# A change to a kernel

A Trainium2 kernel in Tile for eight cores. Each change is traced through the code before it is run; then its result is given, and at the end why.

## The inputs

From the reference program:

~~~python
kernel_name = 'mk_conv_preact_d4_conv_nchw32_r4_824ed0'
~~~

The reference program's inputs, by name, type and shape, before any split over the cores:

~~~text
x: bfloat16 [16, 32, 64, 64]
L0_conv_weights_r: bfloat16 [4, 32, 32, 8, 16]
L0_conv_weights_i: bfloat16 [4, 32, 32, 8, 16]
L1_conv_gain: bfloat16 [1, 6]
L2_conv_weight: bfloat16 [32, 32, 5, 5]
L3_conv_weights: bfloat16 [32, 32, 64, 64]
~~~

## The kernel

This version passes the check below. Parts that the changes do not touch are left out, as marked.

~~~python
import numpy as np
import ml_dtypes
from concourse import mybir
from concourse.libnrt import PhysicalAddress, get_dma_mask_from_physical, logical_to_physical_core_id
BF = mybir.dt.bfloat16
FP = mybir.dt.float32
ALU = mybir.AluOpType
ACT = mybir.ActivationFunctionType
AX = mybir.AxisListType
GROUPS = [list(range(8))]
ALL = ("core_a", "core_b", "hbm")
def input_shard_spec():
    return {
        "x": (ALL, None, None, None),
        "L0_conv_weights_r": (None, None, None, None, ALL),
        "L0_conv_weights_i": (None, None, None, None, ALL),
        "L3_conv_weights": (ALL, None, None, None),
    }
def make_consts():
    C, F = {}, {}
    n = np.arange(64)
    th = 2*np.pi*np.outer(n, n)/64
    cos, sin = np.cos(th), np.sin(th)
    e2 = np.eye(2)
    kxs = list(range(14)) + list(range(50, 64))
    def fwd(halves, extra, order, dc):
        blk = {"r": cos, "-r": -cos, "i": -sin, "-i": sin}
        cols = []
        for a in range(2):
            for k in zip(*halves):
                for kk in k:
                    cols += [blk[order[a][0]][kk], blk[order[a][1]][kk]]
        if extra is not None:
            for a in range(2):
                cols += [blk[order[a][0]][extra], blk[order[a][1]][extra]]
        m = np.array(cols).T
        w = m.shape[1] + (2 if dc else 0)
        out = np.zeros((2, 64, 2, w))
        for p in range(2):
            out[p, :, p, :m.shape[1]] = m
            if dc:
                out[p, :, p, -1] = 0.5
                out[1-p, :, p, -1] = -0.5
        return out.reshape(128, 2*w)
# ... lines 45 to 60 left out
    def fin(cr, ci):
        K = cr.shape[0]
        out = np.zeros((2, 2, 2, 2, K, 2, 64))
        for gb in range(2):
            for p in range(2):
                out[0, gb, gb, p, :, p] = cr
                out[1, gb, gb, p, :, p] = ci
        return np.concatenate(list(out.reshape(4, 4*K, 128)), 1)
# ... lines 69 to 90 left out
    C["sob"] = np.tile(np.concatenate([sm, df], 1)/32, (2, 1))
# ... lines 92 to 119 left out
    P, NB = 8, 6
# ... lines 121 to 130 left out
    F["mw"] = np.repeat(np.tile(np.transpose(wk, (2, 0, 1)), (8, 1, 1)), 2, 0).reshape(128, 48)
    F["hf"] = np.repeat(np.tile(0.5*hk.T, (8, 1)), 2, 0)
# ... lines 133 to 135 left out
    F["bm"] = np.tile(np.eye(2), (64, 1))
    F["avf"] = np.full((128, 128), 1/8192)
    C["b2n"] = -np.sqrt(8)*C["b2"]
    F["sob1"] = np.tile(-C["sob"].sum(0, keepdims=True), (128, 1))
    return C, F
FIRST = ("f0", "avg", "c0", "s0", "c0z", "on0", "fk", "ones")
SECOND = ("k1", "k2", "ident", "e0r", "e0i", "g0")
def kernel(tc, ins, outs):
    nc = tc.nc
    x, out = ins["x"], outs[0]
    C, F = make_consts()
    V, S, T, G = nc.vector, nc.scalar, nc.tensor, nc.gpsimd
    with tc.sbuf_pool(name="sb", bufs=1) as sb, \
# ... lines 149 to 151 left out
        mm, tp = T.matmul, T.transpose
        pid = nc.partition_id()
        def ps():
            return pp.tile([128, 512], FP, name="ps", tag="ps")
        def psb():
            return pp.tile([128, 1024], BF, name="ps", tag="ps")
        def psk():
            return pk.tile([128, 512], FP, name="pk", tag="pk")
        turn = [0]
        def evac(o, i):
            turn[0] += 1
            if turn[0] % 2:
                V.tensor_copy(o, i)
            else:
                S.copy(o, i)
        x0 = sb.tile([128, 16, 2, 64], BF, name="x0")
# ... lines 168 to 171 left out
        K = {}
        def load_consts(names, tag, eng):
# ... lines 174 to 180 left out
            t = sb.tile([128, arr.shape[1]], BF, name="cs_" + tag)
# ... lines 182 to 189 left out
        ft = sb.tile([128, fp.shape[1]], FP, name="cs_f")
        nc.sync.dma_start(out=ft[:], in_=fd[:, :])
        Q, MW, HF, GM, SG = ft[:, 0:128], ft[:, 128:176], ft[:, 176:184], ft[:, 184:200], ft[:, 200:201]
        SOB1 = ft[:, 332:460]
        BM, AVF, SG2 = ft[:, 201:203], ft[:, 203:331], ft[:, 331:332]
        W0 = sb.tile([128, 2, 2, 32, 16], BF, name="W0")
# ... lines 196 to 202 left out
        Wk = sb.tile([128, 32, 2, 64], BF, name="Wk")
# ... lines 204 to 209 left out
        V2 = sb.tile([128, 32, 8, 5], BF, name="V2")
        G.memset(V2[:], 0.0)
        gn = sb.tile([128, 6], BF, name="gn")
        nc.sync.dma_start(out=gn[:], in_=ins["L1_conv_gain"][0:1, :].to_broadcast([128, 6]))
        def late_loads():
            load_consts(tuple(n for n in C if n not in FIRST + SECOND), "c", nc.scalar)
            cw = ins["L2_conv_weight"].rearrange("o c u v -> c o (u v)")
            for hr in range(4):
                nc.scalar.dma_start(
                    out=V2[32 * hr:32 * hr + 32, :, hr:hr + 5, :].rearrange("c o u v -> c o (u v)"), in_=cw)
        wu = sb.tile([128, 512], BF, name="wu")
        V.memset(wu[:], 0.0)
        wq = sb.tile([128, 1], FP, name="wq")
        S.activation(wq[:], wu[:, 0:1], ACT.Sqrt)
        def busy(n):
            p = psk()
            for _ in range(n):
                mm(p[:], lhsT=wu[:, 0:128], rhs=wu[:], start=True, stop=True)
        W0c = sb.tile([128, 14, 2, 2, 32], BF, name="W0c")
        KB = sb.tile([128, 16, 8, 2, 2, 8, 4], BF, name="KB", tag="big")
        KN = sb.tile([128, 8, 2, 2, 8, 4], BF, name="KN")
# ... lines 231 to 234 left out
        def relay0():
            for bd, lo, n in ((0, 0, 6), (1, 6, 8)):
                o = W0c[:, lo:lo + n].rearrange("p k y v o -> p v o k y")
                i = W0[:, bd, :, :, 0:2 * n].rearrange("p v o (k y) -> p v o k y", y=2)
                V.tensor_scalar(o[:, 0], i[:, 0], SG, None, ALU.mult)
                V.tensor_copy(o[:, 1], i[:, 1])
        Ks = sb.tile([128, 8, 17, 8, 4], BF, name="Ks")
        G.memset(Ks[64:128, :, 16].rearrange("p s w o -> p s (w o)"), 0.0)
        X3 = sb.tile([128, 8, 2, 17, 8], BF, name="X3")
        G.memset(X3[64:128, :, :, 16], 0.0)
        kturn = [0]
        def kevac(o, i, eng):
            kturn[0] += 1
            if eng == "V" or (eng is None and kturn[0] % 2):
                V.tensor_copy(o, i)
            else:
                S.copy(o, i)
        YK = sb.tile([128, 2, 132, 32], BF, name="YK", tag="k17")
        def kgen():
# ... lines 254 to 259 left out
            for kp in range(17):
                p = psk()
                m = 128 if kp < 16 else 64
                for a in range(2):
                    for i, n in ((0, "k1"), (1, "k2")):
                        col = 64 * i + 4 * kp if kp < 16 else 128 + 2 * i
                        mm(p[0:m, a * 128:(a + 1) * 128], lhsT=YK[:, a, col:col + m // 32].rearrange("p k c -> p (k c)"),
                           rhs=K[n], start=i == 0, stop=i == 1)
# ... lines 268 to 272 left out
        kit = kgen()
        next(kit)
        def ksteps(n, eng=None):
            for _ in range(n):
                kit.send(eng)
        def a2a(dst, src):
            with tc.collective(replica_groups=GROUPS, shared_outs=[dst[:]], sems=1) as cc:
                (recv,) = cc.sems
                cc.remote_dma_broadcast_einops(dst[:], src[:], remote_sem=recv, rearrange="R p S f -> S p R f")
                cc.wait_inc(recv, 16, acquire=[dst[:]])
        def rstd(name, mean, e2, n, eps=1e-5):
            v = sb.tile([128, n], FP, name=name + "_v")
            V.tensor_tensor(v[:], mean, mean, ALU.mult)
            V.scalar_tensor_tensor(v[:], e2, eps, v[:], ALU.add, ALU.subtract)
            r = sb.tile([128, n], FP, name=name + "_r")
            S.activation(r[:], v[:], ACT.Sqrt)
            V.reciprocal(r[:], r[:])
            return r
        bw = lambda t: t.rearrange("p g (b w) -> p g b w", b=2)
        out_r = {}
        def rstd_c(name, ms):
            t = sb.tile([128, 4, 16], FP, name=name + "_t")
            V.tensor_tensor(t[:].rearrange("p (k b) g -> p k b g", k=2), ms[:].rearrange("p (k g b) -> p k b g", g=16, b=2),
                            GM.unsqueeze(1).unsqueeze(1).to_broadcast([128, 2, 2, 16]), ALU.mult)
            yield
            s = sb.tile([128, 4], FP, name=name + "_sel")
            V.tensor_reduce(s[:], t[:], AX.X, ALU.add)
            yield
            out_r[name] = rstd(name, s[:, 0:2], s[:, 2:4], 2)
        def stats_w(name, xt, sq):
            p = ps()
            for k, t in enumerate((xt, sq)):
                for hb in range(16):
                    mm(p[:, 2 * k:2 * k + 2], lhsT=t[:, 4 * hb:4 * hb + 4].rearrange("p h c -> p (h c)"),
                             rhs=K["on2"], start=hb == 0, stop=hb == 15)
            s = sb.tile([128, 4], FP, name=name + "_s")
            V.tensor_copy(s[:], p[:, 0:4])
            p2 = ps()
            mm(p2[:, 0:4], lhsT=Q, rhs=s[:], start=True, stop=True)
            ms = sb.tile([128, 4], FP, name=name + "_ms")
            V.tensor_copy(ms[:], p2[:, 0:4])
            return ms
        def stats1(p, xt, sq, gs):
            for k, t in enumerate((xt, sq)):
                for g in gs:
                    mm(p[:, 16 * k + g:16 * k + g + 1], lhsT=t[:, g], rhs=K["ones"], start=True, stop=True)
        x0f = x0[:].rearrange("p g b w -> p g (b w)")
        busy(10)
        sq0 = sb.tile([128, 16, 128], BF, name="sq0", tag="sq")
        Y0 = sb.tile([128, 114, 32], BF, name="Y0", tag="Y")
        pst = ps()
        def fwd(Y, xt, f, w, gs, eng):
            for g in gs:
                p = ps()
                mm(p[:, 0:2 * w], lhsT=xt[:, g], rhs=f, start=True, stop=True)
                o, i = Y[:, :, 2 * g:2 * g + 2].rearrange("p k c -> p c k"), p[:, 0:2 * w].rearrange("p (c k) -> p c k", c=2)
                if eng[g] == "V":
                    V.tensor_copy(o, i)
                else:
                    S.copy(o, i)
        def stat_mm(k, t):
            tv = bw(t)
            for a in range(8):
                mm(pst[:, k * 256:(k + 1) * 256].rearrange("p (g b w) -> p g b w", g=16, b=2), lhsT=K["avg"],
                   rhs=tv[:, :, :, 8 * a:8 * a + 8], start=a == 0, stop=a == 7)
        e0 = "SVSVSSVSVSVSVSVS"
        V.tensor_tensor(sq0[:, 0:8], x0f[:, 0:8], x0f[:, 0:8], ALU.mult)
        fwd(Y0, x0f, K["f0"], 114, range(0, 8), e0)
        V.tensor_tensor(sq0[:, 8:16], x0f[:, 8:16], x0f[:, 8:16], ALU.mult)
        stat_mm(0, x0f)
        stat_mm(1, sq0[:])
        fwd(Y0, x0f, K["f0"], 114, range(8, 14), e0)
        ms0 = sb.tile([128, 64], FP, name="ms0")
        V.tensor_reduce(ms0[:], pst[:].rearrange("p (k w) -> p k w", w=8), AX.X, ALU.add)
        c0 = rstd_c("n0", ms0)
        next(c0)
        fwd(Y0, x0f, K["f0"], 114, range(14, 16), e0)
        for _ in c0:
            pass
        r0 = out_r["n0"]
        X0 = sb.tile([128, 8, 2, 14, 2], BF, name="X0")
        p = ps()
        pv = p[:, 0:448].rearrange("p (k b y) -> p k b y", b=2, y=16)
        def lhs(Y, col, n):
            return Y[:, col:col + n].rearrange("p k c -> p (k c)")
        for kp in range(14):
            o = pv[:, kp]
            if kp == 0:
                mm(o[0:64], lhsT=lhs(Y0, 0, 2), rhs=K["c0z"], start=True, stop=False)
                mm(o[0:64], lhsT=lhs(Y0, 112, 2), rhs=K["on0"], start=False, stop=False)
                mm(o[0:64], lhsT=lhs(Y0, 56, 2), rhs=K["s0"], start=False, stop=True)
                mm(o[64:128], lhsT=lhs(Y0, 2, 2), rhs=K["c0"], start=True, stop=False)
                mm(o[64:128], lhsT=lhs(Y0, 58, 2), rhs=K["s0"], start=False, stop=True)
            else:
                mm(o, lhsT=lhs(Y0, 4 * kp, 4), rhs=K["c0"], start=True, stop=False)
                mm(o, lhsT=lhs(Y0, 56 + 4 * kp, 4), rhs=K["s0"], start=False, stop=True)
        for b in range(2):
            V.tensor_scalar(X0[:, :, b].rearrange("p s k y -> p k s y"),
                            pv[:, :, b].rearrange("p k (s y) -> p k s y", y=2), r0[:, b:b + 1], None, ALU.mult)
        X0r = sb.tile([128, 8, 56], BF, name="X0r")
        a2a(X0r, X0[:].rearrange("p s b k y -> p s (b k y)"))
        ksteps(2)
        relay0()
        ksteps(10)
        late_loads()
        busy(1)
        xr = X0r[:].rearrange("p r (b k y) -> p (r b) k y", k=14, y=2)
        p = ps()
        pv0 = p[:, 0:448].rearrange("p (k y r) -> p k y r", k=14, y=2)
        w0v = W0c[:].rearrange("p k y v o -> p k y (v o)")
        for kp in range(14):
            for y in range(2):
                for hf in range(2):
                    lo = 64 * hf
                    mm(pv0[lo:lo + 64, kp, y],
                             lhsT=w0v[lo:lo + 64, kp, y],
                             rhs=xr[lo:lo + 64, :, kp, y], start=True, stop=True)
        P0 = sb.tile([128, 8, 2, 2, 14], BF, name="P0")
        for y in range(2):
            evac(P0[:, :, y].rearrange("p s b k -> p k s b"), pv0[:, :, y].rearrange("p k (s b) -> p k s b", b=2))
        D0 = sb.tile([128, 8, 56], BF, name="D0")
        a2a(D0, P0[:].rearrange("p s y b k -> p s (y b k)"))
        ksteps(12)
        busy(2)
        d0v = D0[:].rearrange("p r (z k) -> p (r z) k", k=14)
        T0 = sb.tile([32, 2, 32, 2, 14], BF, name="T0")
        t0w = T0[:].rearrange("p r o a k -> p a (r o) k")
        for k0 in range(0, 14, 7):
            p = psb()
            for kp in range(k0, k0 + 7):
                tp(p[0:32, (kp - k0) * 128:(kp - k0 + 1) * 128], d0v[:, :, kp], K["ident"])
# ... lines 404 to 406 left out
        Vs = sb.tile([112, 8, 2, 128], BF, name="Vs")
        t0f = T0[:].rearrange("p r o a k -> p r (o a k)")
        for q0 in range(0, 8, 2):
            p = ps()
            for j in range(2):
                for r, e in ((0, "e0r"), (1, "e0i")):
# ... lines 413 to 415 left out
        x1 = sb.tile([128, 16, 128], BF, name="x1")
        x0q = x0[:].rearrange("p (q a) b w -> p a q w b", a=2)
        x1q = x1[:].rearrange("p (q a) (w b) -> p a q w b", a=2, b=2)
        pst = ps()
        sq1 = sb.tile([128, 16, 128], BF, name="sq1", tag="sq")
        for gb in range(2):
            for qh in range(2):
                p = ps()
                for r in range(2):
                    mm(p[:], lhsT=K["g0"][0:112, (2 * r + gb) * 128:(2 * r + gb + 1) * 128],
                             rhs=Vs[:, 4 * qh:4 * qh + 4, r], start=r == 0, stop=r == 1)
                V.tensor_tensor(x1q[:, gb, 4 * qh:4 * qh + 4], p[:].rearrange("p (q w b) -> p q w b", b=2, w=64),
                                x0q[:, gb, 4 * qh:4 * qh + 4], ALU.add)
                gs = slice(8 * qh + gb, 8 * qh + gb + 7, 2)
                S.activation(sq1[:, gs], x1[:, gs], ACT.Square)
                if (gb, qh) != (0, 0):
                    stats1(pst, x1, sq1, last)
                ksteps(2, "S")
                last = range(8 * qh + gb, 8 * qh + gb + 7, 2)
        busy(1)
        stats1(pst, x1, sq1, last)
        ksteps(4, "S")
        mt = sb.tile([128, 6, 8], FP, name="mt")
        V.tensor_tensor(mt[:], MW.rearrange("p (n k) -> p n k", k=8), gn[:].unsqueeze(2).to_broadcast([128, 6, 8]), ALU.mult)
        m0 = sb.tile([128, 8], FP, name="m0")
        V.tensor_reduce(m0[:], mt[:].rearrange("p n k -> p k n"), AX.X, ALU.add)
        V.tensor_scalar(m0[:], m0[:], 0.0, None, ALU.max)
        m1 = sb.tile([128, 8], FP, name="m1")
        V.tensor_tensor(m1[:], m0[:], HF, ALU.mult)
        sm1 = sb.tile([128, 2, 16, 2], FP, name="sm1")
        V.tensor_tensor(sm1[:], pst[:, 0:32].rearrange("p (k g) -> p k g", k=2).unsqueeze(3).to_broadcast([128, 2, 16, 2]),
                        BM.unsqueeze(1).unsqueeze(1).to_broadcast([128, 2, 16, 2]), ALU.mult)
        p = ps()
        mm(p[:, 0:64], lhsT=AVF, rhs=sm1[:].rearrange("p k g b -> p (k g b)"), start=True, stop=True)
        ms1 = sb.tile([128, 64], FP, name="ms1")
        V.tensor_copy(ms1[:], p[:, 0:64])
        r1 = rstd("n1", ms1[:, 0:32], ms1[:, 32:64], 32)
        x1n = sb.tile([128, 16, 128], BF, name="x1n")
        wbv = lambda t, g, n: t[:, g:g + n].rearrange("p g (w b) -> p g w b", b=2)
        gb4 = lambda t, g, n: t[:, 2 * g:2 * g + 2 * n].rearrange("p (g b) -> p g b", b=2).unsqueeze(2).to_broadcast([128, n, 64, 2])
        def norm_v(g, n):
            V.tensor_tensor(wbv(x1n, g, n), wbv(x1, g, n), gb4(r1[:], g, n), ALU.mult)
        def norm_s(g):
            for b in range(2):
                k = 2 * g + b
                S.activation(x1n[:, g, b::2], x1[:, g, b::2], ACT.Copy, scale=r1[:, k:k + 1])
        pe = ps()
        norm_v(0, 2)
        norm_v(2, 2)
# ... lines 465 to 468 left out
            norm_s(g)
        mrb = sb.tile([128, 16, 2], FP, name="mrb")
        V.tensor_tensor(mrb[:], ms1[:, 0:32].rearrange("p (g b) -> p g b", b=2), r1[:].rearrange("p (g b) -> p g b", b=2), ALU.mult)
        V.tensor_tensor(mrb[:], mrb[:], BM.unsqueeze(1).to_broadcast([128, 16, 2]), ALU.mult)
        mrs = sb.tile([128, 1], FP, name="mrs")
        V.tensor_reduce(mrs[:], mrb[:].rearrange("p g b -> p (g b)"), AX.X, ALU.add)
        mrg = sb.tile([128, 16], FP, name="mrg")
        V.tensor_reduce(mrg[:], mrb[:], AX.X, ALU.add)
        mrh = sb.tile([128, 2, 16], BF, name="mrh")
        V.tensor_copy(mrh[:, 0], mrg[:])
        V.tensor_tensor(mrh[:, 1], mrg[:], mrh[:, 0], ALU.subtract)
        for n, g in enumerate((0, 1, 2, 3, 13, 4, 5, 6, 7, 14, 8, 9, 10, 15, 11, 12)):
            mm(pe[:, 0:128], lhsT=x1n[:, g], rhs=K["sob"], start=n == 0, stop=n == 15)
        xm = sb.tile([128, 128], BF, name="xm")
        V.scalar_tensor_tensor(xm[:], SOB1, mrs[:], pe[:, 0:128], ALU.mult, ALU.add)
        p = psk()
        mm(p[:, 0:64], lhsT=K["dw"], rhs=xm[:, 0:64], start=True, stop=True)
        mm(p[:, 64:128], lhsT=K["sw"], rhs=xm[:, 64:128], start=True, stop=True)
        p1 = []
        for g0 in range(0, 16, 4):
            q = ps()
            for j in range(4):
                mm(q[:, 128 * j:128 * j + 128], lhsT=x1n[:, g0 + j], rhs=K["b1"], start=True, stop=True)
            p1.append(q)
        A1 = sb.tile([128, 32, 64], BF, name="A1", tag="t1")
        def a1(k):
            S.copy(A1[:, 8 * k:8 * k + 8].rearrange("p c h -> p (c h)"), p1[k][:])
        ed = sb.tile([128, 128], FP, name="ed")
        S.activation(ed[:], p[:, 0:128], ACT.Square)
        a1(0)
        e2 = sb.tile([128, 64], FP, name="e2")
        V.scalar_tensor_tensor(e2[:], ed[:, 0:64], 1e-6, ed[:, 64:128], ALU.add, ALU.add)
        S.activation(e2[:], e2[:], ACT.Sqrt)
        a1(1)
        a1(2)
        a1(3)
        Sr = sb.tile([128, 8], FP, name="Sr")
        V.tensor_reduce(Sr[:], e2[:].rearrange("p (t a) -> p t a", a=8), AX.X, ALU.add)
        Srb = sb.tile([128, 8], BF, name="Srb")
        V.tensor_copy(Srb[:], Sr[:])
        Sx = sb.tile([128, 8, 8], BF, name="Sx")
        V.tensor_tensor(Sx[:], Srb[:].unsqueeze(2).to_broadcast([128, 8, 8]),
                        K["wtm"].unsqueeze(1).to_broadcast([128, 8, 8]), ALU.mult)
        p = psk()
        mm(p[:, 0:64], lhsT=K["bones"], rhs=Sx[:].rearrange("p a b -> p (a b)"), start=True, stop=True)
        mm(p[:, 64:72], lhsT=K["pavg"], rhs=Srb[:], start=True, stop=True)
        p2 = []
        A2 = sb.tile([128, 32, 64], BF, name="A2", tag="t2")
        for k in range(4):
            q = ps()
            mm(q[:], lhsT=K["b2"], rhs=A1[:, 8 * k:8 * k + 8], start=True, stop=False)
            for i in range(2):
                mm(q[:].rearrange("p (g z k) -> p g z k", g=4, k=8)[:, :, :, 0], lhsT=K["b2n"],
                   rhs=mrh[:, i, 4 * k:4 * k + 4].unsqueeze(2).to_broadcast([128, 4, 16]), start=False, stop=i == 1)
            p2.append(q)
        mx = sb.tile([128, 4], FP, name="mx")
        V.tensor_reduce(mx[:, 0:1], p[:, 0:64], AX.X, ALU.max)
        V.tensor_reduce(mx[:, 1:2], p[:, 0:64], AX.X, ALU.min)
        V.scalar_tensor_tensor(mx[:, 2:3], mx[:, 0:1], 1e-6, mx[:, 1:2], ALU.add, ALU.subtract)
        V.reciprocal(mx[:, 3:4], mx[:, 2:3])
        ee = sb.tile([128, 8], FP, name="ee")
        V.tensor_scalar(ee[:], p[:, 64:72], mx[:, 1:2], mx[:, 3:4], ALU.subtract, ALU.mult)
        Gm = sb.tile([128, 8, 8], FP, name="Gm")
        V.tensor_tensor(Gm[:], ee[:].unsqueeze(2).to_broadcast([128, 8, 8]), m1[:].unsqueeze(1).to_broadcast([128, 8, 8]), ALU.mult)
        V.tensor_tensor(Gm[:], Gm[:], m0[:].unsqueeze(1).to_broadcast([128, 8, 8]), ALU.add)
        gmf = Gm[:].rearrange("p a b -> p (a b)").unsqueeze(1).to_broadcast([128, 8, 64])
        for k in range(4):
            V.tensor_tensor(A2[:, 8 * k:8 * k + 8], p2[k][:].rearrange("p (c h) -> p c h", h=64), gmf, ALU.mult)
        A3 = sb.tile([128, 16, 128], BF, name="A3", tag="t3")
        for g0 in range(0, 16, 4):
            p = ps()
            for j in range(4):
                g = g0 + j
                mm(p[:, 128 * j:128 * j + 128], lhsT=A2[:, 2 * g:2 * g + 2].rearrange("p c h -> p (c h)"), rhs=K["b3"], start=True, stop=True)
            S.copy(A3[:, g0:g0 + 4].rearrange("p g m -> p (g m)"), p[:])
        sq2 = sb.tile([128, 64, 32], BF, name="sq2", tag="sq")
        x2 = sb.tile([128, 68, 32], BF, name="x2")
        for g0 in range(0, 16, 4):
            p = ps()
            for j in range(4):
                g = g0 + j
                mm(p[:, 128 * j:128 * j + 128], lhsT=A3[:, g], rhs=K["b4"], start=True, stop=False)
                mm(p[:, 128 * j:128 * j + 128], lhsT=x1[:, g], rhs=K["idp"], start=False, stop=True)
            (V.tensor_copy if g0 % 8 else S.copy)(x2[:, 1:65, 2 * g0:2 * g0 + 8].rearrange("p h (g c) -> p g h c", c=2),
                                                  p[:].rearrange("p (g h c) -> p g h c", g=4, c=2))
            xs = x2[:, 1:65, 2 * g0:2 * g0 + 8]
            V.tensor_tensor(sq2[:, :, 2 * g0:2 * g0 + 8], xs, xs, ALU.mult)
        for d, s_ in ((0, 2), (65, 63), (66, 62), (67, 3)):
            G.tensor_copy(x2[:, d], x2[:, s_])
        ms2 = stats_w("n2", x2[:, 1:65], sq2[:])
        ksteps(5, "S")
        r2 = rstd("n2", ms2[:, 0:2], ms2[:, 2:4], 2)
        nb2 = sb.tile([128, 2], FP, name="nb2")
        V.scalar_tensor_tensor(nb2[:], ms2[:, 0:2], -1.0, r2[:], ALU.mult, ALU.mult)
        X4 = sb.tile([128, 17, 68, 2], BF, name="X4")
        for i0 in range(0, 17, 3):
            n = min(3, 17 - i0)
            p = ps()
            for j in range(n):
                mm(p[:, 136 * j:136 * j + 136], lhsT=x2[:, 4 * (i0 + j):4 * (i0 + j) + 4].rearrange("p h c -> p (h c)"),
                         rhs=K["pad"], start=True, stop=True)
            pv = p[:, 0:136 * n].rearrange("p (i w b) -> p i w b", b=2, w=68)
            V.tensor_scalar(X4[:, i0:i0 + n, :, 0], pv[:, :, :, 0], r2[:, 0:1], nb2[:, 0:1], ALU.mult, ALU.add)
            S.activation(X4[:, i0:i0 + n, :, 1], pv[:, :, :, 1], ACT.Identity, bias=nb2[:, 1:2], scale=r2[:, 1:2])
        sq3 = sb.tile([128, 32, 64], BF, name="sq3", tag="sq")
        Kr = sb.tile([128, 8, 17, 8, 4], BF, name="Kr")
        Kx = sb.tile([128, 8, 17, 8, 4], BF, name="Kx")
        def k_exchange():
            a2a(Kr[:].rearrange("p r k w m -> p r (k w m)"), Ks[:].rearrange("p s k w a -> p s (k w a)"))
            for lo in range(0, 128, 64):
                for i in range(2):
                    nc.sync.dma_start(out=Kx[lo + 32 * i:lo + 32 * i + 32].rearrange("p r k w m -> p (r k w m)"),
                                      in_=Kr[lo + 32 - 32 * i:lo + 64 - 32 * i].rearrange("p r k w m -> p (r k w m)"))
        def krelay(v, k, n):
            src = Kx if v else Kr
            for hf in range(2):
                ph = slice(64 * hf, 64 * hf + 64)
                if k == 16:
                    if hf:
                        continue
                    o, i = KN[ph, :, hf, v].rearrange("p w r m -> p r w m"), src[ph, :, 16]
                else:
                    o = KB[ph, k:k + n, :, hf, v].rearrange("p k w r m -> p r (k w) m")
                    i = src[ph, :, k:k + n].rearrange("p r k w m -> p r (k w) m")
                if v:
                    V.tensor_scalar(o, i, SG2[ph], None, ALU.mult)
                else:
                    V.tensor_copy(o, i)
        x3 = sb.tile([128, 32, 64], BF, name="x3")
        for h0 in range(0, 16, 4):
            p = ps()
            pv = p[:].rearrange("p (o h r) -> p o h r", h=4, r=4)
            for j in range(4):
                n = 0
                for dib in range(2):
                    for v in range(5):
                        mm(pv[:, :, j], lhsT=X4[:, h0 + j + dib, 4 - v:68 - v].rearrange("p w b -> p (w b)"),
                                 rhs=V2[:, :, 4 - 4 * dib:8 - 4 * dib, v], start=n == 0, stop=n == 9)
                        n += 1
            if h0 == 0:
                ksteps(8)
                k_exchange()
            o = x3[:, :, 4 * h0:4 * h0 + 16]
            V.tensor_tensor(o, p[:].rearrange("p (o h) -> p o h", h=16),
                            x2[:, 1 + 4 * h0:17 + 4 * h0].rearrange("p h c -> p c h"), ALU.add)
            V.tensor_tensor(sq3[:, :, 4 * h0:4 * h0 + 16], o, o, ALU.mult)
            if h0 == 8:
                krelay(0, 16, 1)
                krelay(0, 0, 8)
                krelay(0, 8, 8)
        x3h = sb.tile([128, 16, 128], BF, name="x3h")
        for g0 in range(0, 16, 8):
            p = psb()
            for j in range(8):
                tp(p[:, 128 * j:128 * j + 128], x3[:, 2 * (g0 + j):2 * (g0 + j) + 2].rearrange("p c h -> p (c h)"), K["ident"])
            for j in range(0, 8, 4):
                (V.tensor_copy if j else S.copy)(x3h[:, g0 + j:g0 + j + 4].rearrange("p g m -> p (g m)"), p[:, 128 * j:128 * j + 512])
        pst = ps()
        for k, t in enumerate((x3, sq3)):
            for g in range(16):
                mm(pst[:, 32 * k + 2 * g:32 * k + 2 * g + 2], lhsT=t[:, 2 * g:2 * g + 2].rearrange("p c h -> p (c h)"),
                   rhs=K["on2"], start=True, stop=True)
        sm3 = sb.tile([128, 64], FP, name="sm3")
        ms3 = sb.tile([128, 64], FP, name="ms3")
        Y3 = sb.tile([128, 134, 32], BF, name="Y3", tag="Y")
        e3 = "SVSVSVSVSVSVSVSS"
        fwd(Y3, x3h, K["f3"], 134, range(0, 4), e3)
        V.tensor_copy(sm3[:], pst[:, 0:64])
        p3 = ps()
        mm(p3[:, 0:64], lhsT=AVF, rhs=sm3[:], start=True, stop=True)
        fwd(Y3, x3h, K["f3"], 134, range(4, 8), e3)
        V.tensor_copy(ms3[:], p3[:, 0:64])
        fwd(Y3, x3h, K["f3"], 134, range(8, 10), e3)
        c3 = rstd_c("n3", ms3)
        next(c3)
        fwd(Y3, x3h, K["f3"], 134, range(10, 12), e3)
        next(c3)
        fwd(Y3, x3h, K["f3"], 134, range(12, 16), e3)
        for _ in c3:
            pass
        r3 = out_r["n3"]
        for k0 in range(0, 17, 4):
            n = min(4, 17 - k0)
            p = ps()
            for j in range(n):
                kp = k0 + j
                o = p[:, 128 * j:128 * j + 128]
                if kp == 0:
                    mm(o[0:64], lhsT=lhs(Y3, 0, 2), rhs=K["c3z"], start=True, stop=False)
                    mm(o[0:64], lhsT=lhs(Y3, 132, 2), rhs=K["on3"], start=False, stop=False)
                    mm(o[0:64], lhsT=lhs(Y3, 64, 2), rhs=K["s3"], start=False, stop=True)
                    mm(o[64:128], lhsT=lhs(Y3, 2, 2), rhs=K["c3"], start=True, stop=False)
                    mm(o[64:128], lhsT=lhs(Y3, 66, 2), rhs=K["s3"], start=False, stop=True)
                elif kp == 16:
                    mm(o[0:64], lhsT=lhs(Y3, 128, 2), rhs=K["s3"], start=True, stop=False)
                    mm(o[0:64], lhsT=lhs(Y3, 130, 2), rhs=K["c3n"], start=False, stop=True)
                else:
                    mm(o, lhsT=lhs(Y3, 4 * kp, 4), rhs=K["c3"], start=True, stop=False)
                    mm(o, lhsT=lhs(Y3, 64 + 4 * kp, 4), rhs=K["s3"], start=False, stop=True)
            m = 64 if k0 == 16 else 128
            pv = p[0:m, 0:128 * n].rearrange("p (j b s k) -> p b s j k", b=2, s=8, k=8)
            V.tensor_scalar(X3[0:m, :, 0, k0:k0 + n], pv[:, 0], r3[0:m, 0:1], None, ALU.mult)
            S.activation(X3[0:m, :, 1, k0:k0 + n], pv[:, 1], ACT.Copy, scale=r3[0:m, 1:2])
        X3r = sb.tile([128, 8, 272], BF, name="X3r")
        a2a(X3r, X3[:].rearrange("p s b k w -> p s (b k w)"))
        krelay(1, 16, 1)
        for k in range(0, 16, 8):
            krelay(1, k, 8)
        busy(8)
        xr3 = X3r[:].rearrange("p r (b k w) -> p (r b) k w", k=17, w=8)
        kr3 = KB[:].rearrange("p k w a v r m -> p k w (a v r m)")
        P3 = sb.tile([128, 8, 8, 2, 16], BF, name="P3", tag="t2")
        for k0 in range(0, 16, 4):
            p = ps()
            pv = p[:].rearrange("p (k w r) -> p k w r", k=4, w=8)
            for j in range(4):
# ... lines 685 to 687 left out
                    if kp == 0:
                        mm(pv[:, j, w], lhsT=KN[:, w].rearrange("p a v r m -> p (a v r m)"), rhs=xr3[:, :, 16, w], start=False, stop=True)
            for j in range(4):
                evac(P3[:, :, :, :, k0 + j].rearrange("p s w b -> p w s b"), pv[:, j].rearrange("p w (s b) -> p w s b", b=2))
        D3 = sb.tile([128, 8, 256], BF, name="D3", tag="t3")
        a2a(D3, P3[:].rearrange("p s w b k -> p s (w b k)"))
        busy(2)
        xr = sb.tile([128, 4, 4, 128], BF, name="xr", tag="t1")
        for q in range(4):
            p = psb()
            for hl in range(4):
                tp(p[:, 128 * hl:128 * hl + 128], x3[:, 8 * q:8 * q + 8, hl::4].rearrange("p c h -> p (c h)"), K["ident"])
            evac(xr[:, q].rearrange("p l m -> p (l m)"), p[:, 0:512])
        busy(3)
        d3v = D3[:].rearrange("p r (z k) -> p (r z) k", k=16)
        T3 = sb.tile([128, 2, 32, 2, 16], BF, name="T3")
# ... lines 704 to 707 left out
            pv = p[:].rearrange("p (k a r o) -> p r a o k", a=2, o=32, r=2)
            for r in range(2):
                evac(T3[:, r, :, :, k0:k0 + 8].rearrange("p o a k -> p a o k"), pv[:, r])
        U3 = sb.tile([128, 8, 2, 128], BF, name="U3")
        t3f = T3[:].rearrange("p r o a k -> p r (o a k)")
        of = sb.tile([128, 4, 2, 4, 64], BF, name="of")
        pf = [None]
        def inverse(q, j):
            if j == 0:
                pf[0] = ps()
            p = ps()
            for r, e in ((0, "e3r"), (1, "e3i")):
                mm(p[:, 0:256], lhsT=t3f[:, r, 128 * (2 * q + j):128 * (2 * q + j) + 128], rhs=K[e], start=r == 0, stop=r == 1)
            S.copy(U3[:, 2 * q + j].rearrange("p r w -> p (r w)"), p[:, 0:256])
        def final(q, j):
            p = pf[0]
            for hl in range(4):
                for r in range(2):
                    mm(p[64 * j:64 * j + 64, 128 * hl:128 * hl + 128], lhsT=K["g3"][:, (4 * r + hl) * 64:(4 * r + hl) * 64 + 64],
                       rhs=U3[:, 2 * q + j, r], start=r == 0, stop=r == 1)
        def finish(q, lo, hi):
            V.tensor_tensor(of[lo:hi, q].rearrange("p b l w -> p l w b"),
                            pf[0][lo:hi].rearrange("p (l w b) -> p l w b", l=4, b=2),
                            xr[lo:hi, q].rearrange("p l (w b) -> p l w b", b=2), ALU.add)
        inverse(0, 0)
        final(0, 0)
        finish(0, 0, 64)
        inverse(0, 1)
        final(0, 1)
        finish(0, 64, 128)
        for q in range(1, 4):
            for j in range(2):
                inverse(q, j)
                final(q, j)
            finish(q, 0, 128)
        every = sb.tile([128, 4, 7, 512], BF, name="every", tag="big")
        ov = out.rearrange("b (q c) (h l) w -> q (c h) b (l w)", q=4, l=4)
        chunks = [(0, 0, 64), (0, 64, 128), (1, 0, 128), (2, 0, 128), (3, 0, 128)]
        with tc.collective(replica_groups=GROUPS, shared_outs=[every[:]], sems=5) as cc:
            for n, (q, lo, hi) in enumerate(chunks):
                for arm in tc.SwitchCoreId([mybir.EngineType.Pool], n=512):
                    rank = arm.logical % 8
                    base = arm.logical - rank
                    at = [logical_to_physical_core_id(base + r, arm.node_id_4) for r in range(8)]
                    if rank:
                        pa = PhysicalAddress.from_phys(at[0], node_id=arm.node_id_4)
                        cc.remote_dma(every[lo:hi, q, rank - 1], of[lo:hi, q].rearrange("p b l w -> p (b l w)"),
                                      remote_sem=cc.sems[n], pid=pa.pnc, routing_id=pa.rid,
                                      dma_engine_mask=get_dma_mask_from_physical(arm.pa.phys, at[0]))
                    else:
                        cc.wait_entry_barrier(synchronizes=[every[lo:hi, q]])
                        cc.wait_inc(cc.sems[n], sum(bin(get_dma_mask_from_physical(a, at[0])).count("1") for a in at[1:]),
                                    acquire=[every[lo:hi, q]])
                with tc.If(pid == 0):
                    nc.sync.dma_start(out=ov[q][lo:hi, 0:2], in_=of[lo:hi, q].rearrange("p b l w -> p b (l w)"))
                    nc.sync.dma_start(out=ov[q][lo:hi, 2:16], in_=every[lo:hi, q].rearrange("p r (b f) -> p (r b) f", b=2))
~~~

## The check

Each version is built for the chip and then run in the instruction-level simulator with its race detector on. The run must end, and the outputs must be finite and agree with the reference within bounds. A version can fail by a data race, a semaphore race, a deadlock, NaN or inf, wrong values, a read of memory that it has not written, or a refusal by the build. The simulator fills memory that was never written with NaN and refuses most reads of bytes that still belong to an earlier tile. Tile gives a tile its slot at its first write; tiles of one tag take their slots in the order in which the code first writes them, while other ready work may be reordered; a deadlock over slots is found when the kernel is built. The race detector takes semaphore waits and drains, with what follows from them, as order. Queue order serves between TensorE's matmuls and transposes, except in the row-tile case below; on another engine it does not order a compute instruction's write after an earlier compute instruction's read, whatever the distance. It also counts as data races, when nothing orders them, two engines on one PSUM bank and 32-partition quadrant, reads included; two matmuls from different row tiles of one tiling mode into one bank and quadrant; and two Pool instructions in which different Q7 cores both read or both write the same 16 partitions, the cores being counted from each operand's start partition. A wait on an engine's compute instruction covers its earlier compute instructions. Most reads of SBUF or PSUM bytes last written under another tensor's name are refused, padding included.

## Change 1, to the kernel above

~~~diff
--- before.py
+++ after.py
@@ -317,7 +317,7 @@
                 for g in gs:
                     mm(p[:, 16 * k + g:16 * k + g + 1], lhsT=t[:, g], rhs=K["ones"], start=True, stop=True)
         x0f = x0[:].rearrange("p g b w -> p g (b w)")
-        busy(10)
+        busy(7)
         sq0 = sb.tile([128, 16, 128], BF, name="sq0", tag="sq")
         Y0 = sb.tile([128, 114, 32], BF, name="Y0", tag="Y")
         pst = ps()
@@ -330,23 +330,25 @@
                     V.tensor_copy(o, i)
                 else:
                     S.copy(o, i)
-        def stat_mm(k, t):
+        def stat_mm(k, t, n):
             tv = bw(t)
-            for a in range(8):
+            for a in range(n, n + 2):
                 mm(pst[:, k * 256:(k + 1) * 256].rearrange("p (g b w) -> p g b w", g=16, b=2), lhsT=K["avg"],
                    rhs=tv[:, :, :, 8 * a:8 * a + 8], start=a == 0, stop=a == 7)
-        e0 = "SVSVSSVSVSVSVSVS"
-        V.tensor_tensor(sq0[:, 0:8], x0f[:, 0:8], x0f[:, 0:8], ALU.mult)
-        fwd(Y0, x0f, K["f0"], 114, range(0, 8), e0)
-        V.tensor_tensor(sq0[:, 8:16], x0f[:, 8:16], x0f[:, 8:16], ALU.mult)
-        stat_mm(0, x0f)
-        stat_mm(1, sq0[:])
-        fwd(Y0, x0f, K["f0"], 114, range(8, 14), e0)
+        e0 = "SSSVSVSVSVSVSVSS"
+        for h in (0, 8):
+            V.tensor_tensor(sq0[:, h:h + 8], x0f[:, h:h + 8], x0f[:, h:h + 8], ALU.mult)
+        for g in range(10):
+            fwd(Y0, x0f, K["f0"], 114, (g,), e0)
+            if g < 8:
+                stat_mm(g // 4, sq0[:] if g > 3 else x0f, g % 4 * 2)
         ms0 = sb.tile([128, 64], FP, name="ms0")
         V.tensor_reduce(ms0[:], pst[:].rearrange("p (k w) -> p k w", w=8), AX.X, ALU.add)
         c0 = rstd_c("n0", ms0)
-        next(c0)
-        fwd(Y0, x0f, K["f0"], 114, range(14, 16), e0)
+        for g in range(10, 16):
+            fwd(Y0, x0f, K["f0"], 114, (g,), e0)
+            if g in (11, 13):
+                next(c0)
         for _ in c0:
             pass
         r0 = out_r["n0"]
@@ -372,10 +374,10 @@
         X0r = sb.tile([128, 8, 56], BF, name="X0r")
         a2a(X0r, X0[:].rearrange("p s b k y -> p s (b k y)"))
         ksteps(2)
+        late_loads()
         relay0()
-        ksteps(10)
-        late_loads()
-        busy(1)
+        ksteps(5)
+        busy(3)
         xr = X0r[:].rearrange("p r (b k y) -> p (r b) k y", k=14, y=2)
         p = ps()
         pv0 = p[:, 0:448].rearrange("p (k y r) -> p k y r", k=14, y=2)
@@ -392,8 +394,11 @@
             evac(P0[:, :, y].rearrange("p s b k -> p k s b"), pv0[:, :, y].rearrange("p k (s b) -> p k s b", b=2))
         D0 = sb.tile([128, 8, 56], BF, name="D0")
         a2a(D0, P0[:].rearrange("p s y b k -> p s (y b k)"))
-        ksteps(12)
+        busy(3)
+        ksteps(5)
         busy(2)
+        ksteps(5)
+        busy(1)
         d0v = D0[:].rearrange("p r (z k) -> p (r z) k", k=14)
         T0 = sb.tile([32, 2, 32, 2, 14], BF, name="T0")
         t0w = T0[:].rearrange("p r o a k -> p a (r o) k")
@@ -430,11 +435,10 @@
                 S.activation(sq1[:, gs], x1[:, gs], ACT.Square)
                 if (gb, qh) != (0, 0):
                     stats1(pst, x1, sq1, last)
-                ksteps(2, "S")
+                ksteps(1, "S")
                 last = range(8 * qh + gb, 8 * qh + gb + 7, 2)
         busy(1)
         stats1(pst, x1, sq1, last)
-        ksteps(4, "S")
         mt = sb.tile([128, 6, 8], FP, name="mt")
         V.tensor_tensor(mt[:], MW.rearrange("p (n k) -> p n k", k=8), gn[:].unsqueeze(2).to_broadcast([128, 6, 8]), ALU.mult)
         m0 = sb.tile([128, 8], FP, name="m0")
@@ -447,6 +451,8 @@
                         BM.unsqueeze(1).unsqueeze(1).to_broadcast([128, 2, 16, 2]), ALU.mult)
         p = ps()
         mm(p[:, 0:64], lhsT=AVF, rhs=sm1[:].rearrange("p k g b -> p (k g b)"), start=True, stop=True)
+        ksteps(3, "S")
+        busy(4)
         ms1 = sb.tile([128, 64], FP, name="ms1")
         V.tensor_copy(ms1[:], p[:, 0:64])
         r1 = rstd("n1", ms1[:, 0:32], ms1[:, 32:64], 32)
@@ -472,15 +478,15 @@
         V.tensor_tensor(mrb[:], mrb[:], BM.unsqueeze(1).to_broadcast([128, 16, 2]), ALU.mult)
         mrs = sb.tile([128, 1], FP, name="mrs")
         V.tensor_reduce(mrs[:], mrb[:].rearrange("p g b -> p (g b)"), AX.X, ALU.add)
+        for n, g in enumerate((0, 1, 2, 3, 13, 4, 5, 6, 7, 14, 8, 9, 10, 15, 11, 12)):
+            mm(pe[:, 0:128], lhsT=x1n[:, g], rhs=K["sob"], start=n == 0, stop=n == 15)
+        xm = sb.tile([128, 128], BF, name="xm")
+        V.scalar_tensor_tensor(xm[:], SOB1, mrs[:], pe[:, 0:128], ALU.mult, ALU.add)
         mrg = sb.tile([128, 16], FP, name="mrg")
         V.tensor_reduce(mrg[:], mrb[:], AX.X, ALU.add)
         mrh = sb.tile([128, 2, 16], BF, name="mrh")
         V.tensor_copy(mrh[:, 0], mrg[:])
         V.tensor_tensor(mrh[:, 1], mrg[:], mrh[:, 0], ALU.subtract)
-        for n, g in enumerate((0, 1, 2, 3, 13, 4, 5, 6, 7, 14, 8, 9, 10, 15, 11, 12)):
-            mm(pe[:, 0:128], lhsT=x1n[:, g], rhs=K["sob"], start=n == 0, stop=n == 15)
-        xm = sb.tile([128, 128], BF, name="xm")
-        V.scalar_tensor_tensor(xm[:], SOB1, mrs[:], pe[:, 0:128], ALU.mult, ALU.add)
         p = psk()
         mm(p[:, 0:64], lhsT=K["dw"], rhs=xm[:, 0:64], start=True, stop=True)
         mm(p[:, 64:128], lhsT=K["sw"], rhs=xm[:, 64:128], start=True, stop=True)
@@ -521,6 +527,11 @@
                 mm(q[:].rearrange("p (g z k) -> p g z k", g=4, k=8)[:, :, :, 0], lhsT=K["b2n"],
                    rhs=mrh[:, i, 4 * k:4 * k + 4].unsqueeze(2).to_broadcast([128, 4, 16]), start=False, stop=i == 1)
             p2.append(q)
+        A2r = sb.tile([128, 16, 64], BF, name="A2r")
+        for k in range(2):
+            S.copy(A2r[:, 8 * k:8 * k + 8].rearrange("p c h -> p (c h)"), p2[2 + k][:])
+        ksteps(2, "S")
+        busy(4)
         mx = sb.tile([128, 4], FP, name="mx")
         V.tensor_reduce(mx[:, 0:1], p[:, 0:64], AX.X, ALU.max)
         V.tensor_reduce(mx[:, 1:2], p[:, 0:64], AX.X, ALU.min)
@@ -555,8 +566,9 @@
             V.tensor_tensor(sq2[:, :, 2 * g0:2 * g0 + 8], xs, xs, ALU.mult)
         for d, s_ in ((0, 2), (65, 63), (66, 62), (67, 3)):
             G.tensor_copy(x2[:, d], x2[:, s_])
+        ksteps(5, "S")
         ms2 = stats_w("n2", x2[:, 1:65], sq2[:])
-        ksteps(5, "S")
+        busy(2)
         r2 = rstd("n2", ms2[:, 0:2], ms2[:, 2:4], 2)
         nb2 = sb.tile([128, 2], FP, name="nb2")
         V.scalar_tensor_tensor(nb2[:], ms2[:, 0:2], -1.0, r2[:], ALU.mult, ALU.mult)
@@ -570,6 +582,7 @@
             pv = p[:, 0:136 * n].rearrange("p (i w b) -> p i w b", b=2, w=68)
             V.tensor_scalar(X4[:, i0:i0 + n, :, 0], pv[:, :, :, 0], r2[:, 0:1], nb2[:, 0:1], ALU.mult, ALU.add)
             S.activation(X4[:, i0:i0 + n, :, 1], pv[:, :, :, 1], ACT.Identity, bias=nb2[:, 1:2], scale=r2[:, 1:2])
+        ksteps(3, "S")
         sq3 = sb.tile([128, 32, 64], BF, name="sq3", tag="sq")
         Kr = sb.tile([128, 8, 17, 8, 4], BF, name="Kr")
         Kx = sb.tile([128, 8, 17, 8, 4], BF, name="Kx")
@@ -593,7 +606,7 @@
                 if v:
                     V.tensor_scalar(o, i, SG2[ph], None, ALU.mult)
                 else:
-                    V.tensor_copy(o, i)
+                    G.tensor_copy(o, i)
         x3 = sb.tile([128, 32, 64], BF, name="x3")
         for h0 in range(0, 16, 4):
             p = ps()
@@ -605,14 +618,15 @@
                         mm(pv[:, :, j], lhsT=X4[:, h0 + j + dib, 4 - v:68 - v].rearrange("p w b -> p (w b)"),
                                  rhs=V2[:, :, 4 - 4 * dib:8 - 4 * dib, v], start=n == 0, stop=n == 9)
                         n += 1
-            if h0 == 0:
+            if h0 < 8:
                 ksteps(8)
+            if h0 == 4:
                 k_exchange()
             o = x3[:, :, 4 * h0:4 * h0 + 16]
             V.tensor_tensor(o, p[:].rearrange("p (o h) -> p o h", h=16),
                             x2[:, 1 + 4 * h0:17 + 4 * h0].rearrange("p h c -> p c h"), ALU.add)
             V.tensor_tensor(sq3[:, :, 4 * h0:4 * h0 + 16], o, o, ALU.mult)
-            if h0 == 8:
+            if h0 == 4:
                 krelay(0, 16, 1)
                 krelay(0, 0, 8)
                 krelay(0, 8, 8)
@@ -623,6 +637,7 @@
                 tp(p[:, 128 * j:128 * j + 128], x3[:, 2 * (g0 + j):2 * (g0 + j) + 2].rearrange("p c h -> p (c h)"), K["ident"])
             for j in range(0, 8, 4):
                 (V.tensor_copy if j else S.copy)(x3h[:, g0 + j:g0 + j + 4].rearrange("p g m -> p (g m)"), p[:, 128 * j:128 * j + 512])
+        busy(2)
         pst = ps()
         for k, t in enumerate((x3, sq3)):
             for g in range(16):
@@ -632,18 +647,22 @@
         ms3 = sb.tile([128, 64], FP, name="ms3")
         Y3 = sb.tile([128, 134, 32], BF, name="Y3", tag="Y")
         e3 = "SVSVSVSVSVSVSVSS"
-        fwd(Y3, x3h, K["f3"], 134, range(0, 4), e3)
+        fwd(Y3, x3h, K["f3"], 134, range(0, 2), e3)
         V.tensor_copy(sm3[:], pst[:, 0:64])
+        busy(1)
+        fwd(Y3, x3h, K["f3"], 134, range(2, 6), e3)
         p3 = ps()
         mm(p3[:, 0:64], lhsT=AVF, rhs=sm3[:], start=True, stop=True)
-        fwd(Y3, x3h, K["f3"], 134, range(4, 8), e3)
+        busy(1)
+        fwd(Y3, x3h, K["f3"], 134, range(6, 8), e3)
         V.tensor_copy(ms3[:], p3[:, 0:64])
-        fwd(Y3, x3h, K["f3"], 134, range(8, 10), e3)
         c3 = rstd_c("n3", ms3)
-        next(c3)
-        fwd(Y3, x3h, K["f3"], 134, range(10, 12), e3)
-        next(c3)
-        fwd(Y3, x3h, K["f3"], 134, range(12, 16), e3)
+        for g in range(8, 16):
+            fwd(Y3, x3h, K["f3"], 134, (g,), e3)
+            if g in (9, 11):
+                next(c3)
+            if g in (9, 13):
+                busy(1)
         for _ in c3:
             pass
         r3 = out_r["n3"]
@@ -691,7 +710,7 @@
                 evac(P3[:, :, :, :, k0 + j].rearrange("p s w b -> p w s b"), pv[:, j].rearrange("p w (s b) -> p w s b", b=2))
         D3 = sb.tile([128, 8, 256], BF, name="D3", tag="t3")
         a2a(D3, P3[:].rearrange("p s w b k -> p s (w b k)"))
-        busy(2)
+        busy(4)
         xr = sb.tile([128, 4, 4, 128], BF, name="xr", tag="t1")
         for q in range(4):
             p = psb()
@@ -711,35 +730,36 @@
         U3 = sb.tile([128, 8, 2, 128], BF, name="U3")
         t3f = T3[:].rearrange("p r o a k -> p r (o a k)")
         of = sb.tile([128, 4, 2, 4, 64], BF, name="of")
-        pf = [None]
-        def inverse(q, j):
+        pf = [None] * 4
+        def inverse(n):
+            q, j = divmod(n, 2)
             if j == 0:
-                pf[0] = ps()
-            p = ps()
+                pf[q] = ps()
+            p = psk()
             for r, e in ((0, "e3r"), (1, "e3i")):
-                mm(p[:, 0:256], lhsT=t3f[:, r, 128 * (2 * q + j):128 * (2 * q + j) + 128], rhs=K[e], start=r == 0, stop=r == 1)
-            S.copy(U3[:, 2 * q + j].rearrange("p r w -> p (r w)"), p[:, 0:256])
-        def final(q, j):
-            p = pf[0]
+                mm(p[:, 0:256], lhsT=t3f[:, r, 128 * n:128 * n + 128], rhs=K[e], start=r == 0, stop=r == 1)
+            S.copy(U3[:, n].rearrange("p r w -> p (r w)"), p[:, 0:256])
+        def final(n):
+            q, j = divmod(n, 2)
+            p = pf[q]
             for hl in range(4):
                 for r in range(2):
                     mm(p[64 * j:64 * j + 64, 128 * hl:128 * hl + 128], lhsT=K["g3"][:, (4 * r + hl) * 64:(4 * r + hl) * 64 + 64],
-                       rhs=U3[:, 2 * q + j, r], start=r == 0, stop=r == 1)
+                       rhs=U3[:, n, r], start=r == 0, stop=r == 1)
         def finish(q, lo, hi):
             V.tensor_tensor(of[lo:hi, q].rearrange("p b l w -> p l w b"),
-                            pf[0][lo:hi].rearrange("p (l w b) -> p l w b", l=4, b=2),
+                            pf[q][lo:hi].rearrange("p (l w b) -> p l w b", l=4, b=2),
                             xr[lo:hi, q].rearrange("p l (w b) -> p l w b", b=2), ALU.add)
-        inverse(0, 0)
-        final(0, 0)
-        finish(0, 0, 64)
-        inverse(0, 1)
-        final(0, 1)
-        finish(0, 64, 128)
-        for q in range(1, 4):
-            for j in range(2):
-                inverse(q, j)
-                final(q, j)
-            finish(q, 0, 128)
+        inverse(0)
+        inverse(1)
+        for n in range(8):
+            final(n)
+            if n < 6:
+                inverse(n + 2)
+            if n < 2:
+                finish(0, 64 * n, 64 * n + 64)
+            elif n % 2:
+                finish(n // 2, 0, 128)
         every = sb.tile([128, 4, 7, 512], BF, name="every", tag="big")
         ov = out.rearrange("b (q c) (h l) w -> q (c h) b (l w)", q=4, l=4)
         chunks = [(0, 0, 64), (0, 64, 128), (1, 0, 128), (2, 0, 128), (3, 0, 128)]
~~~

### Trace

1. Hunks in diff order.
 - `busy(10)` becomes 7: psk tiles, `wu`.
 - `stat_mm(k, t, n)` is split into pairs of `a` and interleaved with `fwd`: `pst`, `sq0`, `Y0`, `e0`.
 - `next(c0)` moves to g 11 and 13.
 - `late_loads()` goes before `relay0()`; ksteps and busy counts are redistributed around both small all-to-alls, the x1 loop and `ms1`.
 - `mrg`/`mrh` go after `xm`.
 - New `A2r` (128 x 16 x 64 BF, 2 KiB per partition), two `S.copy` from `p2[2]` and `p2[3]`, then `ksteps(2, "S")` and `busy(4)` while `p` (psk) is live.
 - `ksteps(5, "S")` goes before `stats_w`; `busy(2)` is added; `ksteps(3, "S")` follows X4.
 - `krelay` with v=0 moves from `V` to `G`; `k_exchange` and the relays go to h0 == 4.
 - Y3's `fwd` calls are regrouped around `sm3`, `ms3` and `c3`.
 - `inverse`/`final`/`finish` are re-indexed, with psk for `inverse` and `pf` as a list of four.

2. `stat_mm` by hand. At g=0, k=0, t=x0f, n=0: a=0 with start=True, then a=1. At g=3, n=6: a=6, then a=7 with stop=True. At g=4, k=1, t=sq0, n=0: a=0 start. At g=7: a=7 stop. Does the second group's start harm the first, both being in one bank? The Trainium skill's PSUM page says `first_mm` clears the written-bits of the whole bank but not its data. The k=0 group has had its a=7 by then, and nothing adds to columns 0:256 afterwards. The `fwd` matmuls in between write other ps tiles, hence other banks. Both `sq0` halves are written before the loop, and the reduce over `pst` stands after g=9. Closed.

3. Y0 coverage: g 0..9 and then 10..15, all 16, and `e0` has 16 letters. `rstd_c` has two yields: `next` at g=11 runs to the first, at g=13 to the second, and `for _ in c0` finishes and sets `out_r["n0"]`. For n3 the `next` calls are at g=9 and 11, after `V.tensor_copy(ms3[:], p3[:, 0:64])`; groups 0-1, 2-5, 6-7 and 8-15 cover Y3. `sm3` is copied before the `p3` matmul reads it. Closed.

4. The step count. Old sends: 2+10+12+4·2+4+5+8 = 49. New sends: 2+5+5+5 = 17; 4·1 gives 21; +3 = 24; +2 = 26; +5 = 31; +3 = 34; `if h0 < 8: ksteps(8)` runs at h0=0 and h0=4, giving 50. That is one more `kit.send` than before. Does the fiftieth meet the end of the generator, which would raise StopIteration out of `ksteps`? Printed lines show 17 `kp` trips. YK's 32 columns would make 32 more steps natural, but the first stage and every yield, including any tail yield, are in the left-out lines of `kgen`. The passing code shows only that 49 sends are survived and that they complete Ks. This stays an open risk.

5. Is Ks complete at `k_exchange`? It is now called at h0 == 4, after the second `ksteps(8)`, with 50 sends done where 49 sufficed. `Ks[64:128, :, 16]` still comes from the early memset. Closed by `if h0 == 4: k_exchange()` standing after the ksteps line.

6. `krelay` on Pool: `G.tensor_copy(o, i)`. Kr and KB/KN are SBUF bf16, so no PSUM operand. The pattern for KB is p, r, (k w), m: w steps 128 elements and k steps 1024, so 8 w merge with k, leaving three free dims. Legal.

7. Does Pool race with itself? hf=0 runs on partitions 0-63 and hf=1 on 64-127; counted from the start partition both use cores 0-3, on disjoint partitions. All reads of Kr by Pool share that mapping. KB and KN also need zero blocks, whose writer is in left-out lines. If a full-height Pool memset wrote them, cores 4-7 would have written 64-127 and cores 0-3 now write there. Is anything ordering the two?

8. The halo `G.tensor_copy(x2[:, d], x2[:, s_])` follows such a memset on Pool. The X4 matmuls read `x2` rows 0..67, so TensorE waits on Pool, which covers its earlier compute instructions. The conv and its ksteps come later in code, kevac fills Ks, the all-to-all sends it, and `cc.wait_inc(recv, 16, acquire=[dst[:]])` precedes the relay. The dependency on Kr therefore puts a wait chain between them, provided a late kgen matmul stays behind X4 on TensorE as written. Ready work could move, but the printed order supports the chain.

9. Can Pool block the exchange it waits for? The send of Kr stands before the relay in the code and its input is Ks alone. The later X3 exchange needs X3, which needs x3 and not KB. No cycle. `krelay(1, ...)` still runs on V on the v=1 bytes, disjoint from v=0, and the matmuls read KB after both.

10. A2r: who reads it? The loop `V.tensor_tensor(A2[:, 8 * k:8 * k + 8], p2[k][:]...` is unchanged and still reads p2[2] and p2[3]. The copy is therefore dead but harmless to values. ScalarE and VectorE both read those banks; Tile serializes two engines on one bank, so no bank conflict follows. The space grows by 2 KiB; the total cannot be formed from printed lines.

11. `p` (psk) is live across the new `ksteps(2, "S")` and `busy(4)`. Could slots lock? If a kgen matmul needs p's slot, it waits for `mx` and `ee` on VectorE. Those need p, `m0` and `m1` only, and nothing later on TensorE or ScalarE. `kgen` has its own local `p`, so the name is not overwritten. Closed.

12. Moving `mrg`/`mrh` down: `xm` uses `mrs`, which is computed above; outside the moved lines, `mrh` is first read in the p2 loop below. `late_loads` before `relay0` shares no tile with it.

13. The tail. inverse(0) and inverse(1); n=0: final(0), inverse(2) sets pf[1], finish(0, 0, 64). n=1: final(1), inverse(3), finish(0, 64, 128). n=3: final(3), inverse(5), finish(1, 0, 128). n=7: final(7), finish(3, 0, 128). Each pf[q] is set by inverse(2q) before final(2q), and first written there, in tag order. U3[:, n] is copied before final(n).

14. finish(0, 0, 64) reads quadrants 0-1 of pf[0] while final(1) writes quadrants 2-3. The PSUM page says different quadrants of one bank do not collide, and final(1)'s start clears only its own quadrants. In `final`, each hl pair closes before the next start, so no open sum is cut. Psk tiles of `inverse` are freed by the U3 copies. Closed.

15. Weighing: no printed line yields a certain fault. The riskiest new access is the Pool write of KB, ordered by the `wait_inc` on Kr after the halo chain. The fiftieth kgen step is the remaining doubt, and would end the build if no spare yield exists. A pass is forecast with moderate confidence.

Verdict before the run: it passes the check (chance of passing: 64 in 100).

### Result

The version passed the check.

## Why change 1 passed

A near version read memory that it had not written, or went out of bounds:

~~~text
concourse.bass_interp.WorkerFailure: Worker process crashed during simulation: 1 (exit code 1)
Worker 1 raised RuntimeError: Attempt to read data for sbuf tensor Ks_156 (id: 19) accessed memory that's partially uninitialized
~~~

From that version to this one:

~~~diff
--- before.py
+++ after.py
@@ -620,5 +620,5 @@
                         n += 1
             if h0 < 8:
-                ksteps(7)
+                ksteps(8)
             if h0 == 4:
                 k_exchange()
~~~

The risk sits at `k_exchange()`, whose `a2a` sends all of `Ks`. `Ks` is filled in slices as `kit.send` advances `kgen`, and only `Ks[64:128, :, 16]` is set beforehand by `G.memset`. So every step that writes it must be issued earlier in the code.

Printed sends total 49 in the passing kernel (2+10+12+8+4+5+8). After the change they total 50: 2+5+5+5, then 4, 3, 2, 5, 3 and 8+8. The exchange stands after the second `ksteps(8)`, at `h0 == 4`, so all 50 come first.

The near version has `ksteps(7)` there. That gives 48 sends, and its run ended in a read of `Ks_156` that is "partially uninitialized"; the reader is likely the exchange. Since 49 sufficed before and 48 did not here, one missing send already leaves a part of `Ks` unwritten, and two trips of `ksteps(8)` cover it. The fiftieth send also returned, so `kgen` did not end early; the yield that allows it is in left-out lines.

The rule comes from the code and the message: Tile orders a read after writes already issued, and cannot supply a write that the code has not yet issued.

On a chip. No chip run of this version is shown, and a pass in the simulator leaves that open.

The trace in hindsight. The forecast was right. Step 5 decided it: "50 sends done where 49 sufficed"; the recount gives 49 before and 50 after, and the near version's 48 fails.

Step 11 has one detail wrong, without effect on its conclusion: `mx` and `ee` read only `p` and `mx`, while `m0` and `m1` are read by `Gm`. Step 4 left open whether the fiftieth `kit.send` raises StopIteration; the run shows that it does not. Its remark on "32 more steps" was a guess about left-out `kgen` lines. Steps 7 and 8 rested on the unprinted writer of the zero blocks of KB and KN; the run reported no race there. Step 10 could not form the space total, and the build accepted it.

To carry over. When the steps of a generator that fills a buffer are redistributed over a kernel, add up all sends that stand before the first read of that buffer and compare with the count that the earlier version needed; one or two too few leave bytes unwritten.
